# A change to a kernel

A Trainium2 kernel in Tile. Each change is traced through the code before it is run; then its result is given, and at the end why.

## The inputs

From the reference program:

~~~python
kernel_name = 'mk_seq_postln_d4_jaxref_r4_6b13e6'
~~~

The reference program's inputs, by name, type and shape:

~~~text
L0_attn_x: float32 [2, 1024, 1024]
L0_attn_Wqk_w: float32 [256, 1024]
L0_attn_Wqk_b: float32 [256]
L0_attn_Wv_w: float32 [128, 1024]
L0_attn_Wv_b: float32 [128]
L0_attn_Wo_w: float32 [1024, 128]
L0_attn_Wo_b: float32 [1024]
L0_ffn_up: float32 [16, 64, 256]
L0_ffn_down: float32 [16, 256, 64]
L0_ffn_perm: int32 [1024]
L1_attn_conv_w: float32 [3, 1024, 768]
L1_attn_conv_b: float32 [768]
L1_attn_wq: float32 [256, 16, 64]
L1_attn_bq: float32 [16, 64]
L1_attn_wk: float32 [256, 16, 64]
L1_attn_bk: float32 [16, 64]
L1_attn_wv: float32 [256, 16, 64]
L1_attn_bv: float32 [16, 64]
L1_attn_wo: float32 [16, 64, 256]
L1_attn_bo: float32 [256]
L1_attn_proj_w: float32 [256, 1024]
L1_attn_proj_b: float32 [1024]
L1_ffn_weight: float32 [1024, 1024]
L1_ffn_bias: float32 [1024]
L1_ffn_gate_w: float32 [8, 1024]
L1_ffn_in_channel_scale: float32 [8, 1024]
L1_ffn_out_channel_scale: float32 [8, 1024]
L2_attn_in_proj_w: float32 [1024, 4096]
L2_attn_conv_w: float32 [2048, 4]
L2_attn_conv_b: float32 [2048]
L2_attn_x_proj_w: float32 [96, 2048]
L2_attn_dt_proj_w: float32 [2048, 64]
L2_attn_dt_bias: float32 [2048]
L2_attn_A_log: float32 [2048, 16]
L2_attn_D_param: float32 [2048]
L2_attn_out_proj_w: float32 [1024, 2048]
L2_attn_dt_ln_w: float32 [64]
L2_attn_B_ln_w: float32 [16]
L2_attn_C_ln_w: float32 [16]
L2_ffn_w_packed: int32 [1024, 512]
L2_ffn_w_scales: float32 [1024, 8]
L2_ffn_perm: int32 [1024]
L2_ffn_bias: float32 [1024]
L3_attn_Wqkv: float32 [1024, 768]
L3_attn_bqkv: float32 [768]
L3_attn_Wo: float32 [256, 1024]
L3_attn_bo: float32 [1024]
L3_ffn_base_W: float32 [1024, 1024]
L3_ffn_base_b: float32 [1024]
L3_ffn_router_W: float32 [15, 1024]
L3_ffn_router_b: float32 [15]
L3_ffn_A: float32 [8, 16, 1024]
L3_ffn_B: float32 [8, 1024, 16]
L3_ffn_expert_map: int32 [15]
~~~

## The kernel

This version passes the check below. Parts that the changes do not touch are left out, as marked.

~~~python
import math
from contextlib import ExitStack
import concourse.bass as bass
import concourse.tile as tile
from concourse import mybir
from concourse.masks import make_identity
F = mybir.dt.float32
I = mybir.dt.int32
R = mybir.dt.float32r
AF = mybir.ActivationFunctionType
ALU = mybir.AluOpType
AX = mybir.AxisListType
PSUM = bass.MemoryType.PSUM
DRAM = bass.MemoryType.DRAM
P = 128
B = 2
S = 1024
D = 1024
NT = S // P
KD = D // P
HALF = 512
WB = 8
class Net:
    def __init__(self, ctx, tc, ins, out):
# ... lines 25 to 28 left out
        self.bp = ctx.enter_context(tc.tile_pool(name="bp", bufs=2))
# ... lines 30 to 35 left out
        self.x = c.tile([P, NT, D], F, name="x")
# ... lines 37 to 48 left out
    def nm(self, s):
        self.count += 1
        return f"{s}_{self.count}"
    def ps(self):
        return self.pp.tile([P, HALF], F, tag="ps", name=self.nm("ps"))
# ... lines 54 to 65 left out
    def row(self, name):
        t = self.bp.tile([P, D], F, tag="row", name=self.nm("row"))
        self.nc.sync.dma_start(t, self.i[name].partition_broadcast(P))
        return t
    def evac(self, out, in_):
# ... lines 71 to 73 left out
        else:
            self.nc.scalar.copy(out, in_)
# ... lines 76 to 103 left out
    def add_row(self, row, tt):
        self.nc.gpsimd.tensor_tensor(self.x[:, tt, :], self.x[:, tt, :], row, ALU.add)
# ... lines 106 to 162 left out
    def l0(self, b):
# ... lines 164 to 166 left out
        row = self.row("l0_bo")
        up = [self.w(i["l0_up"][j]) for j in range(2)]
        down = [self.w(i["l0_down"][j]) for j in range(2)]
        xd, yd = [[self.dp.tile([D, HALF], F, name=self.nm(n)) for _ in range(2)] for n in ("xd", "yd")]
        with self.tc.tile_pool(name=self.nm("l0a"), bufs=1) as lp, self.tc.tile_pool(name=self.nm("l0b"), bufs=2) as tp:
# ... lines 172 to 184 left out
            for tt in range(4):
                self.add_row(row, tt)
# ... lines 187 to 192 left out
            def qkv(s, th, scalar):
# ... lines 194 to 217 left out
                for a in range(2):
                    nc.scalar.copy(v[2 * th + a][:, :, :, 0:16], pv[:, 2 * a : 2 * a + 2])
# ... lines 220 to 284 left out
                    on = tp.tile([P, 16, 16], F, tag="on", name=self.nm("on"))
# ... lines 286 to 398 left out
            with self.tc.manual_schedule():
# ... lines 400 to 414 left out
                for tt in range(4, NT):
                    self.add_row(row, tt)
# ... lines 417 to 435 left out
    def l1_attn(self, b, yd, op):
        nc, i = self.nc, self.i
        row = self.row("l1_projb")
        with self.tc.tile_pool(name=self.nm("l1a"), bufs=1) as lp, self.tc.tile_pool(name=self.nm("l1s"), bufs=2) as spool:
# ... lines 440 to 453 left out
            bv = self.row("l1_bv")
            gate = self.param(op, "l1_gate", [P, KD, 32])
            qkv = lp.tile([P, 6, S], F, name=self.nm("qkv"))
            vh = lp.tile([P, 4, D], F, name=self.nm("vh"))
# ... lines 458 to 462 left out
            if b == 0:
                self.cvd = self.dp.tile([6, 2, P, D], F, name=self.nm("cvd"))
# ... lines 465 to 592 left out
            def attend(calls, per):
# ... lines 594 to 648 left out
                def outputs(n):
# ... lines 650 to 662 left out
                    nc.scalar.copy(qh[:, 4 * g : 4 * g + 4, tt * P : (tt + 1) * P], po.rearrange("p (a t) -> p a t", a=4))
# ... lines 664 to 726 left out
            with self.tc.manual_schedule():
# ... lines 728 to 732 left out
                for co in range(6):
# ... lines 734 to 738 left out
                    for tt in range(4 * co, min(4 * co + 4, NT)):
                        calls.append(lambda tt=tt: self.add_row(row, tt))
# ... lines 741 to 751 left out
    def l1_ffn(self, b, project, early):
        nc, i = self.nc, self.i
        row = self.row("l1_fb")
        with self.tc.tile_pool(name=self.nm("l1f"), bufs=1) as lp, self.tc.tile_pool(name=self.nm("l1t"), bufs=2) as tp:
            gate, ics, ocs = early
            ws = lp.tile([P, KD, D], R, name=self.nm("ws"))
            part = self.param(lp, "l1_part", [32, 4])
            rT = lp.tile([32, S], R, name=self.nm("rT"))
            ic, oc = [lp.tile([32, D], R, name=self.nm(n)) for n in ("ic", "oc")]
            parts, os = {}, {}
            def stack(out, in_, c):
                n = in_.shape[-1]
                hi = tp.tile([32, D], R, tag="ph", bufs=1, name=self.nm("ph"))[:, :n]
                t = tp.tile([32, D], F, tag="pt", bufs=1, name=self.nm("pt"))[:, :n]
                nc.scalar.copy(hi, in_)
# ... lines 767 to 771 left out
            def route(th):
                w = {}
                def logits():
                    w["l"] = tp.tile([P, HALF], F, tag="lT", bufs=1, name=self.nm("lT"))
                    nc.scalar.copy(w["l"], self.thin(gate, th))
# ... lines 777 to 802 left out
            def scale_in(tt):
                hi, lo = parts[tt] = [tp.tile([P, KD, P], R, tag=t, name=self.nm(t)) for t in ("hi", "lo")]
                for g in range(2):
                    ks = slice(4 * g, 4 * g + 4)
                    xs = self.xT[:, ks, 1 + tt * P : 1 + (tt + 1) * P]
                    nc.scalar.copy(hi[:, ks, :], xs)
                    nc.vector.tensor_tensor(lo[:, ks, :], xs, hi[:, ks, :].bitcast(F), ALU.subtract)
            def scale_out(tt):
                for nh in range(2):
# ... lines 812 to 816 left out
                    nc.scalar.copy(os[tt, nh], p)
# ... lines 818 to 827 left out
            with self.tc.manual_schedule():
# ... lines 829 to 851 left out
                self.add_row(row, 0)
                for n in range(NT):
                    if n + 1 < NT:
                        self.add_row(row, n + 1)
# ... lines 856 to 888 left out
    def l2_attn(self, b, ready, last):
# ... lines 890 to 893 left out
        with (
            self.tc.tile_pool(name=self.nm("l2a"), bufs=1) as lp,
            self.tc.tile_pool(name=self.nm("l2q"), bufs=3) as qp,
            self.tc.tile_pool(name=self.nm("l2t"), bufs=2) as tp,
        ):
# ... lines 899 to 913 left out
            for j in range(2):
                nc.scalar.copy(rep[:, 8 * j : 8 * j + 8, :].rearrange("p g n -> p (g n)"), self.w(i["l2_rep"][j]))
# ... lines 916 to 918 left out
            def tmp(tag, bufs=2, n=HALF):
                return tp.tile([P, n], F, tag=tag, bufs=bufs, name=self.nm(tag))
            def dram(tag, shape, dtype=F):
                return [[self.dp.tile(shape, dtype, name=self.nm(tag)) for _ in range(NCH)] for _ in range(2)]
            xcd, szd, yd = [dram(t, [P, HALF]) for t in ("xcd", "szd", "yd")]
            dxd = dram("dxd", [32, 4, HALF])
            ZB = 3
            px, norms, hl, hs, dA, py, xs = {}, {}, {}, {}, {}, {}, {}
            diag = {}
            late = {}
            def at(k, f, *args):
                late.setdefault(k, []).append((f, args))
            def l2_x(u, c, p):
                xp = tmp("xp", 1, HALF + 3)
                nc.scalar.copy(xp[:, 0:3], hist[:, c, :])
                nc.scalar.copy(xp[:, 3:], p)
                nc.scalar.copy(hist[:, c, :], xp[:, HALF:])
                nc.scalar.activation(p, xp[:, 0:HALF], AF.Identity, scale=cw[:, c, 0:1], bias=cb[:, c : c + 1])
                return xp
            def l2_taps(c, p, xp):
                for k in range(1, 4):
                    nc.vector.scalar_tensor_tensor(p, xp[:, k : k + HALF], cw[:, c, k : k + 1], p, ALU.mult, ALU.add)
            def l2_silu(u, c, p):
                acc = tmp("xo")
                self.other = True
                nc.scalar.activation(acc, p, AF.Silu)
                nc.sync.dma_start(xcd[u][c][:], acc)
                return acc
            def l2_px(u, c, acc):
                if c == 0:
                    px[u] = self.ps()
                nc.tensor.matmul(
                    px[u][:NF, :], wx[:, c * NF : (c + 1) * NF], acc, start=c == 0, stop=c == NCH - 1
                )
            quarter = []
            def l2_in(u, c):
                u0 = u * HALF
                p = self.ps()
                w = ready.pop(0) if ready else self.w(i["l2_in"][c])
                self.mm(p, [(w[:, k * P : (k + 1) * P], self.xcols(k, u0, HALF)) for k in range(KD)])
                if c:
                    l2_px(u, c - 1, xo.pop())
                elif u == 0:
                    last()
                xp = l2_x(u, c, p)
                l2_taps(c, p, xp)
                xo.append(l2_silu(u, c, p))
                if b == 0 and u == 0:
                    if c % 4 == 0:
                        quarter.append(self.l2_dequant(c // 4))
                    elif c % 4 < 3:
                        quarter[-1](c % 4 - 1)
            def l2_norm(u):
                raw = tmp("xo")
                nc.scalar.copy(raw[:NF, :], px.pop(u)[:NF, :])
                p = self.ps()
                for tt in range(4):
                    nc.tensor.transpose(
                        p[:, tt * NF : (tt + 1) * NF], raw[:NF, tt * P : (tt + 1) * P], self.ident[:NF, :NF]
                    )
                pn = tmp("pn", 1, 4 * NF)
                nc.scalar.activation(pn, p[:, : 4 * NF], AF.Square)
                ss = self.small([P, 4, 3], "ss")
                parts = ((0, NR), (NR, N), (NR + N, N))
                pnv, pv = [t.rearrange("p (t f) -> p t f", f=NF) for t in (pn, p[:, : 4 * NF])]
                for j, (lo, n) in enumerate(parts):
                    nc.vector.tensor_reduce(ss[:, :, j], pnv[:, :, lo : lo + n], AX.X, ALU.add)
                nc.vector.tensor_scalar(ss[:, :, 0:1], ss[:, :, 0:1], 1.0 / NR, 1e-6, ALU.mult, ALU.add)
                nc.vector.tensor_scalar(ss[:, :, 1:3], ss[:, :, 1:3], 1.0 / N, 1e-6, ALU.mult, ALU.add)
                rr = self.small([P, 4, 3], "rr")
                self.rsqrt(rr, ss)
                for tt in range(4):
                    for j, (lo, n) in enumerate(parts):
                        nc.vector.scalar_tensor_tensor(
                            pnv[:, tt, lo : lo + n], pv[:, tt, lo : lo + n], rr[:, tt, j : j + 1],
                            lnw[:, lo : lo + n], ALU.mult, ALU.mult,
                        )
                return pnv
            def l2_spread(u, pnv):
                pT = self.ps()
                for tt in range(4):
                    nc.tensor.transpose(pT[:NF, tt * P : (tt + 1) * P], pnv[:, tt, :], self.ident)
                dbc = tp.tile([NF + 1, HALF], F, tag="dbc", bufs=2, name=self.nm("dbc"))
                nc.scalar.copy(dbc[:NF, :], pT[:NF, :])
                nc.gpsimd.memset(dbc[NF : NF + 1, :], 1.0)
                bcd = self.dp.tile([2 * N, HALF], F, name=self.nm("bcd"))
                nc.sync.dma_start(bcd[:], dbc[NR:NF, :])
                br, cr = tmp("br"), tmp("cr", 1)
                for t, r0 in ((br, 0), (cr, N)):
# ... lines 1008 to 1015 stand in the diff
                    p, wd[c // 8][: NF + 1, (c % 8) * P : (c % 8 + 1) * P], norms[u][0], start=True, stop=True
                )
                xs[u, c] = xc = tmp("xi")
                at(k + 3, nc.sync.dma_start, xc, xcd[u][c][:])
                e, one, lg = tmp("e", 1), tmp("one", 1), tmp("lg", 1)
                dt, dtx = lg, e
                rl = tmp("rl", 1)
                def act1():
                    nc.scalar.activation(rl, p, AF.Relu)
                    nc.scalar.activation(e, p, AF.Abs)
                    nc.scalar.activation(e, e, AF.Exp, scale=-1.0)
                def act2():
                    nc.scalar.activation(one, e, AF.Identity, bias=self.one)
                    nc.scalar.activation(lg, one, AF.Ln)
                    nc.scalar.activation(one, one, AF.Identity, bias=neg)
                def pool1():
                    nc.gpsimd.tensor_tensor(e, e, one, ALU.subtract)
                    nc.gpsimd.tensor_tensor(lg, lg, e, ALU.add)
                def sum1():
                    nc.gpsimd.tensor_tensor(dt, lg, rl, ALU.add)
                def times_x():
                    nc.gpsimd.tensor_tensor(dtx, dt, xc, ALU.mult)
                    for j in range(4):
                        nc.sync.dma_start(dxd[u][c][:, j, :], dtx[32 * j : 32 * j + 32, :])
                def parts():
                    hi, lo = hl[u, c] = [tp.tile([P, HALF], R, tag=t, bufs=2, name=self.nm(t)) for t in ("hi", "lo")]
                    nc.scalar.copy(hi, dt)
                    nc.gpsimd.tensor_tensor(lo, dt, hi.bitcast(F), ALU.subtract)
                for n, f in ((1, act1), (2, act2), (3, pool1), (4, sum1), (5, times_x), (7, parts)):
                    at(k + n, f)
            def of(k):
                return k // SL, k % SL // 8, k % 8 // 2, k % 2
            def rows(k):
                u, c, q, jj = of(k)
                h = qp.tile([P, 2, HALF], F, tag="h", bufs=9, name=self.nm("h"))
                src = dxd[u][c][8 * q : 8 * q + 8, 2 * jj : 2 * jj + 2, :].rearrange("d j t -> d (j t)")
                nc.sync.dma_start(
                    h.rearrange("p j t -> p (j t)"), src.unsqueeze(0).to_broadcast([N, 8, 2 * HALF])
                )
                hs[k] = h
            def times_b(k):
                nc.gpsimd.tensor_tensor(
                    hs[k], hs[k], norms[of(k)[0]][1].unsqueeze(1).to_broadcast([P, 2, HALF]), ALU.mult
                )
            def decay(k, m):
                u, c, q, jj = of(k)
                dA[k, m] = self.ps()
                for n in range(2):
                    nc.tensor.matmul(dA[k, m], rep[:, 8 * jj + 4 * m + q, :], hl[u, c][n], start=n == 0, stop=n == 1)
                g = 16 * c + 4 * q + 2 * jj + m
                nc.scalar.activation(dA[k, m], dA[k, m], AF.Exp, scale=A[:, g : g + 1])
            def scan(k, m):
                u, c, q, jj = of(k)
                g = 16 * c + 4 * q + 2 * jj + m
                nc.vector.tensor_tensor_scan(
                    hs[k][:, m, :], dA.pop((k, m)), hs[k][:, m, :], hst[:, g : g + 1] if u else 0.0, ALU.mult, ALU.add
                )
            def keep(k):
                u, c, q, jj = of(k)
                if u == 0:
                    g = 16 * c + 4 * q + 2 * jj
                    nc.scalar.copy(hst[:, g : g + 2], hs[k][:, :, HALF - 1])
            def times_c(k):
                nc.vector.tensor_tensor(
                    hs[k], hs[k], norms[of(k)[0]][3].unsqueeze(1).to_broadcast([P, 2, HALF]), ALU.mult
                )
            def states(k):
                u, c, q, _ = of(k)
                if q == 0:
                    py[u, c] = self.ps()
                    nc.tensor.matmul(py[u, c], diag.pop((u, c)), xs.pop((u, c)), start=True, stop=False)
                for j in range(4):
                    nc.tensor.matmul(
                        py[u, c][32 * j : 32 * j + 32, :], self.sel[:, q, :], hs[k - 1 + j // 2][:, j % 2, :],
                        start=False, stop=q == 3,
                    )
            def skip(u, c):
                diag[u, c] = tmp("dg", 1, P)
                nc.scalar.activation(diag[u, c], self.ident, AF.Identity, scale=dpar[:, c : c + 1])
            def y_in(k):
                u, c = k // SL, k % SL // 8
                sz = tmp("zs", 1)
# ... lines 1098 to 1114 left out
                            p, w["w"][:, k * P : (k + 1) * P], self.xcols(k, u0, HALF), start=k == 0, stop=k == KD - 1
                        )
                        if k == KD - 1:
                            def x():
                                w["x"] = l2_x(u, c, p)
                            at(now + 1, x)
                            at(now + 2, lambda: l2_taps(c, p, w["x"]))
                            def s():
                                w["s"] = l2_silu(u, c, p)
                                self.table()
                            at(now + 3, s)
                    return load, [(call, k) for k in range(KD)]
                return [one(u, c) for c in range(NCH)]
            def xproj(u):
                def one(c2):
                    w = {}
                    def load():
                        w["x"] = self.w()
                        for n in range(2):
                            nc.sync.dma_start(w["x"][:, n * HALF : (n + 1) * HALF], xcd[u][2 * c2 + n][:])
                    def call(n, now):
                        l2_px(u, 2 * c2 + n, w["x"][:, n * HALF : (n + 1) * HALF])
                        if 2 * c2 + n == NCH - 1:
                            at(now + 1, lambda: at(now + 3, l2_spread, u, l2_norm(u)))
                    return load, [(call, n) for n in range(2)]
                return [one(c2) for c2 in range(NCH // 2)]
            def gates(u):
                zs = []
                def one(c):
                    w = {}
                    def load():
                        w["w"] = self.w(i["l2_in"][16 + c])
                    def call(k, now):
                        if k == 0:
                            w["p"] = self.ps()
                        p = w["p"]
                        nc.tensor.matmul(
                            p, w["w"][:, k * P : (k + 1) * P], self.xcols(k, u * HALF, HALF), start=k == 0, stop=k == KD - 1
                        )
                        if k == KD - 1:
                            def z():
                                zs.append((c, tmp("zo", ZB)))
                                nc.scalar.copy(zs[-1][1], p)
                            at(now + 1, z)
                            if c % 2:
                                def silu():
                                    self.other = True
                                    for cc, zo in zs:
                                        nc.scalar.activation(zo, zo, AF.Silu)
                                        nc.sync.dma_start(szd[u][cc][:], zo)
                                    zs.clear()
                                    self.table()
                                at(now + 2, silu)
                    return load, [(call, k) for k in range(KD)]
                return [one(c) for c in range(NCH)]
            def outs(u):
                w = {}
                def load(nh, pr, c2):
                    wt = self.w(i["l2_out"][nh, c2])
                    y = self.w()[:, :HALF].rearrange("p (c t) -> p c t", c=2)
                    for cc in range(2):
                        nc.sync.dma_start(y[:, cc, :], yd[u][2 * c2 + cc][:, pr * 2 * P : (pr + 1) * 2 * P])
                    w["w", nh, pr, c2] = wt, y
                def call(nh, pr, c2, cc, t, now):
                    if c2 == 0 and cc == 0:
                        w[nh, pr, t] = self.ps()
                    p = w[nh, pr, t]
                    wt, y = w["w", nh, pr, c2]
                    last = c2 == NCH // 2 - 1 and cc == 1
                    nc.tensor.matmul(
                        p, y[:, cc, t * P : (t + 1) * P], wt[:, cc * HALF : (cc + 1) * HALF],
                        start=c2 == 0 and cc == 0, stop=last,
                    )
                    if last:
                        at(now + 1, self.add_x, 4 * u + 2 * pr + t, nh, p)
                gap = [(None,)] * 6
                return [
                    (
                        lambda v=(nh, pr, c2): load(*v),
                        gap * (c2 == 0) + [(call, nh, pr, c2, cc, t) for cc in range(2) for t in range(2)],
                    )
                    for pr in range(2) for nh in range(2) for c2 in range(NCH // 2)
                ]
            xo = []
            for c in range(NCH):
                l2_in(0, c)
            l2_px(0, NCH - 1, xo.pop())
            BEFORE = 23
            with self.tc.manual_schedule():
                todo, ahead = [], []
                def take(units, lead):
                    for n, (load, calls) in enumerate(units):
                        ahead.append((len(todo) - lead, load))
                        todo.extend(calls)
                take(gates(0), 20)
                take(ins(1), 20)
                z1 = gates(1)
                take(z1[:2], 20)
                take(xproj(1), 4)
                take(z1[2:], 20)
                taken = 0
                at(-BEFORE, lambda: at(4 - BEFORE, l2_spread, 0, l2_norm(0)))
                for k in range(-BEFORE, 2 * SL + 6):
                    if -16 <= k < 2 * SL - 16 and k % 8 == 0:
                        l2_dt((k + 16) // SL, (k + 16) % SL // 8, k)
                    if k == SL + 12:
                        take(outs(0), 8)
                    if k == -1 or k == SL:
                        l2_cr(max(k, 0) // SL)
                    n = 3 if k < -1 else 2 + (k % 8 == 0) if k < SL else 2 - (k % 4 == 3)
                    batch = []
                    for _ in range(n):
                        while ahead and ahead[0][0] <= taken:
                            ahead.pop(0)[1]()
                        if taken < len(todo):
                            batch.append(todo[taken])
                            taken += 1
                    def pe(last=False):
                        while batch and (last or len(batch) > n - 1):
                            f, *args = batch.pop(0)
                            if f:
                                f(*args, k)
                    live = 0 <= k < 2 * SL
                    if 0 <= k + 6 < 2 * SL:
                        rows(k + 6)
                    if 0 <= k + 2 < 2 * SL:
                        times_b(k + 2)
                    if 0 <= k - 1 < 2 * SL:
                        keep(k - 1)
                    pe()
                    for m in range(2):
                        if live:
                            scan(k, m)
                        if 0 <= k + 1 < 2 * SL:
                            decay(k + 1, m)
                        if m:
                            break
                        if k % 2 == 1 and 0 <= k - 2 < 2 * SL:
                            states(k - 2)
                        for f, args in late.pop(k, []):
                            f(*args)
                        pe(True)
                    if 0 <= k - 1 < 2 * SL:
                        times_c(k - 1)
                    if live and k % 8 == 4:
                        v = y_in(k)
                        at(k + 6, lambda k=k, v=v: y_out(k, v))
                    if live and k % 8 == 0:
                        skip(k // SL, k % SL // 8)
                while late:
                    for f, args in late.pop(min(late)):
                        f(*args)
        return yd[1]
    def l2_dequant(self, c):
        nc, i = self.nc, self.i
        if c == 0:
            self.wq = self.dp.tile([D, D], F, name=self.nm("wq"))
        idx = self.small([P, 2], "idx", I)
        nc.sync.dma_start(idx, i["l2_perm"][:, c, :])
        sc = self.w()
        for g in range(2):
            nc.sync.dma_start(sc[64 * g : 64 * g + 64, :], i["l2_scales"][2 * c + g].partition_broadcast(64))
        pk = self.w().bitcast(I)
        nc.sync.dma_start(pk, i["l2_packed"][c * P : (c + 1) * P, :])
        def rows(s):
            f = self.w()
# ... lines 1281 to 1293 left out
    def late(self, b, yd):
        nc, i = self.nc, self.i
        NCH, NR = 16, 15
        rows = {"l2_fb": self.row("l2_fb"), "l3_bo": self.row("l3_bo")}
        with self.tc.tile_pool(name=self.nm("l3a"), bufs=1) as lp, self.tc.tile_pool(name=self.nm("l3p"), bufs=2) as tp:
# ... lines 1299 to 1314 left out
            before = lp.tile([P, NR, NR], F, name=self.nm("before"))
# ... lines 1316 to 1322 left out
            wb = self.param(lp, "l3_B", [P, D])
# ... lines 1324 to 1326 left out
            def turn_x(tt, row):
                self.to_xT(tt)
                nc.gpsimd.tensor_tensor(self.x[:, tt, :], self.x[:, tt, :], row, ALU.add)
# ... lines 1330 to 1435 left out
            def route(th):
                lT = tp.tile([P, HALF], F, tag="lT", bufs=1, name=self.nm("lT"))
                nc.scalar.copy(lT, self.thin(rw, th))
# ... lines 1439 to 1489 left out
            with self.tc.manual_schedule():
# ... lines 1491 to 1515 left out
                row = self.row("l3_fb")
                wo = [self.w(i["l3_wo"][k]) for k in range(2)]
                wa = lp.tile([P, D], F, name=self.nm("wa"))
# ... lines 1519 to 1521 left out
                for n in range(1, NT + 1):
# ... lines 1523 to 1532 left out
                    if n >= 7:
                        turn_x(n - 7, row)
                self.ln_scale(2)
                join(wo, 3)
                turn_x(2, row)
                self.ln_scale(3)
                mix(1)
                turn_x(3, row)
# ... lines 1541 to 1547 left out
                for n in range(NT):
# ... lines 1549 to 1556 left out
                    for tt in late:
                        turn_x(tt, row)
# ... lines 1559 to 1570 left out
def net_kernel(tc, ins, out):
    with ExitStack() as ctx:
# ... lines 1573 to 1575 left out
        for b in range(B):
            for tt in range(4):
                net.to_xT(tt)
            with tc.tile_pool(name=net.nm("l1o"), bufs=1) as op:
                w = net.l1_ffn(b, *net.l1_attn(b, net.l0(b), op))
            net.late(b, net.l2_attn(b, *w))
def layouts(g):
# ... lines 1583 to 1587 left out
    def wide(w):
        return rows(np.concatenate([w, np.zeros((32 - w.shape[0], D), np.float32)]).T, 8)[0].reshape(P, KD, 32)
# ... lines 1590 to 1592 left out
    w = g("L0_attn_Wqk_w").reshape(P, 2, D)
# ... lines 1594 to 1650 left out
    o["l3_A"] = rows(g("L3_ffn_A").reshape(P, D).T, 8)[0]
# ... lines 1652 to 1654 left out
def kernel(**inputs):
# ... lines 1656 to 1664 left out
    out = nc.dram_tensor("out", (B, S, D), F, kind="ExternalOutput").ap()
# ... lines 1666 to 1669 left out
~~~

## The check

Each version is built for the chip and then run in the instruction-level simulator with its race detector on. The run must end, and the outputs must be finite and agree with the reference within bounds. A version can fail by a data race, a semaphore race, a deadlock, NaN or inf, wrong values, a read of memory that it has not written, or a refusal by the build. The simulator fills memory that was never written with NaN and refuses most reads of bytes that still belong to an earlier tile. Tile gives a tile its slot at its first write; tiles of one tag take their slots in the order in which the code first writes them, while other ready work may be reordered; a deadlock over slots is found when the kernel is built.

## Change 1, to the kernel above

~~~diff
--- before.py
+++ after.py
@@ -1008,8 +1008,7 @@
                     nc.sync.dma_start(t, bcd[r0 : r0 + N, :].unsqueeze(1).to_broadcast([N, 8, HALF]))
                 norms[u] = [dbc, br, cr, None]
             def l2_cr(u):
-                norms[u][3] = self.ps()
-                nc.scalar.copy(norms[u][3], norms[u][2])
+                norms[u][3] = norms[u][2]
             def l2_dt(u, c, k):
                 p = self.ps()
                 nc.tensor.matmul(
~~~

### Trace

1. The diff has one hunk, in `l2_cr(u)`. Two lines go: `norms[u][3] = self.ps()`, which takes a PSUM tile of tag "ps", and the ScalarE copy of `norms[u][2]` into it. One line comes: `norms[u][3] = norms[u][2]`, an alias of the SBUF tile `cr`, which is [P, 512] fp32. The tag "cr" comes from `br, cr = tmp("br"), tmp("cr", 1)`, so it has one slot. The only printed user of `norms[u][3]` is `times_c`.

2. Is the new operand legal and of the right shape? `times_c` is a VectorE `tensor_tensor` on `hs[k]` ([P, 2, HALF], SBUF) and `norms[..][3].unsqueeze(1).to_broadcast([P, 2, HALF])`. `cr` has the same [P, 512] shape as the PSUM tile had. Both inputs are whole tiles starting at partition 0, so they share a start quadrant, and the Trainium skill's VectorE page ties its hang to different start quadrants. Two SBUF inputs can contend with a GpSimd read for the shared port, which costs only time. Operand legality closes.

3. Are the bytes written before the first read? In `l2_spread`, `for t, r0 in ((br, 0), (cr, N))` with `nc.sync.dma_start(t, bcd[...])` fills all 16 * 8 = 128 partitions. For u=0 the call `at(-BEFORE, lambda: at(4 - BEFORE, l2_spread, ...))` puts this at k=-19. The first `times_c(0)` is at k=1. Contents are the same fp32 values as the removed copy gave. This closes.

4. What was the lifetime of `cr` before? The only reader of `norms[u][2]` was the copy in `l2_cr`, at k=-1 for u=0 and k=SL for u=1. So the single slot was free from k=-1 on. Now `cr` of u=0 is read by `times_c(k-1)` for k-1 = 0..SL-1. `of(k)` takes c as `k % SL // 8`, and `gates` indexes `l2_in` at `16 + c`, giving NCH = 16 and SL = 128. The last read for u=0 is therefore written at k=128.

5. When is `cr` of u=1 first written? The work list holds gates(0) 16*8 = 128 calls, ins(1) 128, z1[:2] 16, and xproj(1) 8*2 = 16, so the last xproj call is number 288. Trips k=-23..-2 take 3 each, 66 in all; k=-1 takes 2, giving 68. From k=0 each eight trips take 17, so after k=95 the count is 68 + 12*17 = 272. Then k=96 takes 3 (275), and 97..102 take 2 each (287). Call 288 falls at k=103.

6. That call does `at(now + 1, lambda: at(now + 3, l2_spread, u, l2_norm(u)))`: `l2_norm(1)` at k=104 and `l2_spread(1)` at k=106. This agrees with `l2_dt(1, 0, 112)`, which reads `norms[1][0]` at k = SL-16 = 112. Thus the second `cr` is first written at k=106, while `times_c` of 105 through 127 are still to come.

7. Can the one slot change hands at k=106? The release of `cr` of u=0 depends on all its accessors, the last being `times_c(127)`. The write of `cr` of u=1 is a DMA on `nc.sync`, and must wait for that release. Does `times_c(127)` need anything behind that DMA?

8. At k=106 `rows(112)` is issued before the late list runs. `rows(113)` comes at k=107 by `nc.sync.dma_start(h..., src...)`, behind the waiting `cr` DMA on the same issuing queue. `rows(127)` is issued at k=121. `times_c(127)` needs `hs[127]`, hence `rows(127)`. The cycle is: `cr`(1) DMA waits for `times_c(127)`, which waits for `rows(127)`, which stands behind the `cr`(1) DMA. The "h" tag has 9 slots, so all remaining rows could not be fetched earlier anyway.

9. Could reordering break the cycle by letting the rows go first? The code is inside `with self.tc.manual_schedule():`, whose name and whose hand-numbered trips point to written order being kept. Its implementation is not printed. If other DMAs could overtake, `l2_dt(1, ..)` needs only `dbc`, and the cycle would dissolve; this remains a small chance.

10. PSUM: removal of `self.ps()` twice leaves fewer live "ps" tiles, and no other line reads the removed copy. The ScalarE copy removed carries no wait other than on the `cr` DMA, which `times_c` now takes itself. No fault there.

11. Ranking: values, shapes and operand rules are clean. The fault is the one-slot tag "cr", whose u=0 tile must live to k=128 while the u=1 tile is written at k=106, ahead of the sync DMAs that the remaining reads need. The forecast is a slot deadlock, found when the kernel is built.

Verdict before the run: it deadlocks (chance of passing: 5 in 100).

### Result

The version deadlocked.

~~~text
DeadlockException: Deadlock detected!
Tile cr_2134_9075 (needed by I-9077, InstDMACopy from kernel.py::1008) is waiting for a slot of tag 'cr' of pool 'l2t_1257' (bufs=1); all of that tag's slots are held by cr_1505_6013.
If the tiles on a line above must be live at the same time, raise bufs= for their tag or give some of them another tag.
  line 1665, in kernel: with tile.TileContext(nc) as tc:
~~~

## Trying a fix

Steps 4 to 8 found this fault. In the message, cr_1505_6013 is the u=0 tile, which the alias keeps alive until times_c(127). Tile cr_2134_9075 is the u=1 tile, which the InstDMACopy I-9077 of line 1008 fills from l2_spread at k=106. Tag 'cr' has bufs=1. Filling cr after times_c(127) cures it within that one slot.

~~~diff
--- before.py
+++ after.py
@@ -1004,10 +1004,11 @@
                 bcd = self.dp.tile([2 * N, HALF], F, name=self.nm("bcd"))
                 nc.sync.dma_start(bcd[:], dbc[NR:NF, :])
-                br, cr = tmp("br"), tmp("cr", 1)
-                for t, r0 in ((br, 0), (cr, N)):
-                    nc.sync.dma_start(t, bcd[r0 : r0 + N, :].unsqueeze(1).to_broadcast([N, 8, HALF]))
-                norms[u] = [dbc, br, cr, None]
+                br = tmp("br")
+                nc.sync.dma_start(br, bcd[0:N, :].unsqueeze(1).to_broadcast([N, 8, HALF]))
+                norms[u] = [dbc, br, bcd, None]
             def l2_cr(u):
-                norms[u][3] = norms[u][2]
+                cr = tmp("cr", 1)
+                nc.sync.dma_start(cr, norms[u][2][N : 2 * N, :].unsqueeze(1).to_broadcast([N, 8, HALF]))
+                norms[u][3] = cr
             def l2_dt(u, c, k):
                 p = self.ps()
@@ -1219,6 +1220,4 @@
                     if k == SL + 12:
                         take(outs(0), 8)
-                    if k == -1 or k == SL:
-                        l2_cr(max(k, 0) // SL)
                     n = 3 if k < -1 else 2 + (k % 8 == 0) if k < SL else 2 - (k % 4 == 3)
                     batch = []
@@ -1256,4 +1255,6 @@
                     if 0 <= k - 1 < 2 * SL:
                         times_c(k - 1)
+                    if k == -1 or k == SL:
+                        l2_cr(max(k, 0) // SL)
                     if live and k % 8 == 4:
                         v = y_in(k)
~~~

At k=128 the second cr is written after times_c(127) and before times_c(128) at k=129. The DMAs ahead of it on nc.sync, up to rows(134), need no later read: hs[125], whose slot rows(134) takes, is finished with by states(125) at k=127. SBUF use does not grow. The remaining risks are the longer life of the DRAM tile bcd, whose pool settings are not printed, and an unprinted user of norms[u][2]; both look unlikely. Chance of passing: 88 in 100.

The patched version passed the check.

The run confirms that the slot changes hands with no new SBUF space, and that keeping `bcd` as a source for longer passes; the patched version was not run on a chip. The patch cures the fault for the check, and the SBUF tile `cr` still replaces the PSUM copy. It gives up the early fill of `cr` for u=1, from trip 106 to trip 128, one trip before its first reader.

## Why change 1 failed

A slot passes on only after every accessor of the tile in it, so inside `manual_schedule()` the waiting write must not stand ahead, on its own engine, of work that those accessors need. The rule comes from Tile's releases and the order within each queue. Before the change the copy in `l2_cr` read `cr` for u=0 at k=-1, and `times_c` read PSUM, so the slot was free long before `l2_spread(1)`.

On a chip. The build stops while the instructions are being ordered, so no program exists and nothing reaches a chip.

The trace in hindsight. Steps 4 to 8 decided it, and they hold. SL = 128 and the 16 channels were inferred from printed indexing, not from a printed constant.

Step 10 is false where it says the copy "carries no wait other than on the `cr` DMA": it was also the first write of a `self.ps()` tile, so it waited for a "ps" slot. Nothing in the verdict hangs on it.

The result settles step 9's doubt for this write: the later row loads did not get past it. Step 8's detour over `rows(127)` is not named by the message, but it carries weight. At odd k, `rows(k + 6)` is written before `states(k - 2)` has read `hs[k - 3]`, which makes ten "h" tiles on nine slots, and that kernel passes. A last read written later is thus not a deadlock by itself; it becomes one where the read needs work behind the waiting write.

To carry over. When a copy is replaced by an alias of its source, recount the source tile's lifetime to the last reader of the alias, and compare it with the trip in which the next tile of that tag is first written and with `bufs`. Then ask whether the last reader needs anything queued behind that write.
